# A change to a kernel

A Trainium2 kernel in raw Bass. Each change is traced through the code before it is run; then its result is given, and at the end why.

## The inputs

From the reference program:

~~~python
kernel_name = 'mk_gnn_resnorm_d1_gnn_r32_07c37c'
_drawn_inputs = setup_inputs
def setup_inputs(seed: int=0):
    np.random.seed(seed)
    _w = jnp.asarray
    def _rec_inputs():
        import jax
        import jax.numpy as jnp
        _gk = jax.random.key(seed)
        x = -0.000202 + 1 * jax.random.normal(jax.random.fold_in(_gk, 1), (50000, 128), jnp.float32)
        src = jax.random.randint(jax.random.fold_in(_gk, 2), (25000,), 0, 50000, jnp.int32)
        dst = jnp.minimum((50000 * jax.random.uniform(jax.random.fold_in(_gk, 3), (25000,)) ** 2.0).astype(jnp.int32), 49999)
        _o = jnp.argsort(dst, stable=True)
        src = src[_o]
        dst = dst[_o]
        return (x, src, dst)
    x, src, dst = _rec_inputs()
    def _L0_gnn_setup():
        import jax, jax.numpy as jnp
        import numpy as np
        N, E, D, H = (50000, 25000, 128, 4)
        DH = D // H
        BN_EPS = 1e-05
        key = jax.random.key(seed)
        ks = jax.random.split(key, 16)
        s = 0.02
        inp = {'x': jax.random.normal(ks[0], (N, D), dtype=jnp.float32), 'edge_index': jax.random.randint(ks[1], (2, E), 0, N, dtype=jnp.int64), 'Wk': jax.random.normal(ks[2], (D, D), dtype=jnp.float32) * s, 'bk': jnp.zeros((D,), jnp.float32), 'Wm': jax.random.normal(ks[3], (D, D), dtype=jnp.float32) * s, 'bm': jnp.zeros((D,), jnp.float32), 'Wq': jax.random.normal(ks[4], (D, D), dtype=jnp.float32) * s, 'bq': jnp.zeros((D,), jnp.float32), 'W1': jax.random.normal(ks[5], (D, D), dtype=jnp.float32) * s, 'b1': jnp.zeros((D,), jnp.float32), 'gamma': jnp.ones((D,), jnp.float32), 'beta': jnp.zeros((D,), jnp.float32), 'W2': jax.random.normal(ks[6], (D, D), dtype=jnp.float32) * s, 'b2': jnp.zeros((D,), jnp.float32)}
        return inp
    _L0_gnn_all = _L0_gnn_setup()
    _L0_gnn_in = {k: v for k, v in _L0_gnn_all.items() if k in ('Wk', 'bk', 'Wm', 'bm', 'Wq', 'bq', 'W1', 'b1', 'gamma', 'beta', 'W2', 'b2')}
    del _L0_gnn_all
    return {'x': x, 'src': src, 'dst': dst, 'L0_gnn_Wk': _L0_gnn_in['Wk'], 'L0_gnn_bk': _L0_gnn_in['bk'], 'L0_gnn_Wm': _L0_gnn_in['Wm'], 'L0_gnn_bm': _L0_gnn_in['bm'], 'L0_gnn_Wq': _L0_gnn_in['Wq'], 'L0_gnn_bq': _L0_gnn_in['bq'], 'L0_gnn_W1': _L0_gnn_in['W1'], 'L0_gnn_b1': _L0_gnn_in['b1'], 'L0_gnn_gamma': _L0_gnn_in['gamma'], 'L0_gnn_beta': _L0_gnn_in['beta'], 'L0_gnn_W2': _L0_gnn_in['W2'], 'L0_gnn_b2': _L0_gnn_in['b2']}
def setup_inputs(seed=0):
    import zlib
    import numpy as np
    out = dict(_drawn_inputs(seed))
    spreads = {'L0_gnn_bk': (0.0, 0.8),
     'L0_gnn_bm': (0.0, 0.1),
     'L0_gnn_bq': (0.0, 0.8),
     'L0_gnn_b1': (0.0, 0.8),
     'L0_gnn_gamma': (1.0, 0.547),
     'L0_gnn_beta': (0.0, 0.503),
     'L0_gnn_b2': (0.0, 0.1)}
    factors = {'L0_gnn_Wk': 8.0, 'L0_gnn_Wq': 8.0}
    for name, (base, spread) in spreads.items():
        noise = np.random.default_rng([zlib.crc32(name.encode()), seed]).standard_normal(out[name].shape)
        drawn = base * np.exp(spread * noise) if base else spread * noise
        out[name] = jnp.asarray(drawn.astype(out[name].dtype))
    for name, factor in factors.items():
        out[name] = (out[name] * factor).astype(out[name].dtype)
    return out
~~~

## The kernel

This version passes the check below. Parts that the changes do not touch are left out, as marked.

~~~python
import math
from contextlib import ExitStack
import concourse.bass as bass
from concourse import mybir
F32 = mybir.dt.float32
BF16 = mybir.dt.bfloat16
I32 = mybir.dt.int32
U16 = mybir.dt.uint16
ALU = mybir.AluOpType
ACT = mybir.ActivationFunctionType
AX = mybir.AxisListType
N = 50000
E = 25000
D = 128
H = 4
DH = D // H
EPS = 1e-5
P = 128
TILES = -(-E // P)
U = 7
GROUPS = TILES // U
GW = U * P
ROWS = TILES * P
SORT = 256
SR = TILES // 2
LP = E // SORT
CN = 14
CHUNK = P * CN
# ... lines 29 to 36 stand in the diff
EARLY = 19
PLACE = 17
SHADE = 24
EXTRA = {8: 24, 11: 25, 14: 26, 17: 27}
BLANK = 7
WIDE = SORT + P
ROOM = 8224
LOW = -1.0e30
SKIP = 100000
HALF = N // 2
assert CHUNKS == GROUPS
TAIL = 4
TURNS = [(min(c * CHUNK, N - CHUNK), CN) for c in range(CHUNKS - 1, 0, -1)] + [(P * TAIL, CN - TAIL), (0, TAIL)]
# ... lines 50 to 56 stand in the diff
    return sum(len(pieces(i)) for i in range(k))
def open_below(g):
    return min([TURNS[k][0] for k in range(DENSE_TURNS) if after(k) < GROUPS - 1 - g])
def build(nc, x, src, dst, Wk, bk, Wm, bm, Wq, bq, W1, b1, gamma, beta, W2, b2, y):
    ctx = ExitStack()
    with ctx:
        def sb(name, shape, dt=F32):
            return ctx.enter_context(nc.sbuf_tensor(name, shape, dt))
        def sem(name):
            return ctx.enter_context(nc.semaphore(name))
        z_d = nc.dram_tensor("z_d", [N, D], F32).ap()
        alpha_d = nc.dram_tensor("alpha_d", [ROWS, H], F32).ap()
        same_d = nc.dram_tensor("same_d", [P * SORT], BF16).ap()
        last_d = nc.dram_tensor("last_d", [P * SORT], BF16).ap()
        ident = sb("ident", [P, P])
# ... lines 72 to 74 left out
        sel = sb("sel", [3 * 32, GW], BF16)
# ... lines 76 to 86 left out
        big = sb("big", [P, ROWS])
# ... lines 88 to 92 left out
        rows = sb("rows", [P, 5, GW])
        ringA = sb("ringA", [P, 2, GW])
        ringB = sb("ringB", [P, 2, GW])
        zring = sb("zring", [P, 4, GW])
        flags = sb("flags", [P, 2, GW + 2], BF16)
        small = sb("small", [P, H])
        stage = sb("stage", [P, 2], I32)
        sc = sb("sc", [P, GROUPS * 32 + 4])
        gs = sb("gs", [P, H * TILES])
        sums = sb("sums", [P, 2, GROUPS])
# ... lines 103 to 109 left out
        lnst = sb("lnst", [P, 4, CN * 6])
        lnsm = sb("lnsm", [P, 4, 8, CN])
        rest_row = lnst[:, :, :].rearrange("p a n -> p (a n)")[0:1, 0:2 * D]
# ... lines 113 to 138 left out
        raw = area[:, 0:2 * SORT].bitcast(I32)
        turn = area[:, 2304:2304 + 5 * SORT].rearrange("p (k n) -> p k n", k=5)
        moved = area[:, 0:3 * WIDE].rearrange("p (a n) -> p a n", a=3)
        far = [area[:, (3 + i) * WIDE:(4 + i) * WIDE].bitcast(I32) for i in range(2)]
        going = area[:, 5 * WIDE:6 * WIDE].bitcast(I32)
        loose = area[:, 2304:2304 + 6 * SORT].rearrange("p (a n) -> p a n", a=6)
        seg, fwd, bwd = (area[:, i * (H + 1) * SORT:(i + 1) * (H + 1) * SORT] for i in range(3))
        both = room[:, 3 * (H + 1) * SORT:3 * (H + 1) * SORT + 4 * SORT]
        negs = key
        spots = t1[:, 0:4 * PT]
        xin = [room[:, i * CW:(i + 1) * CW] for i in range(4)]
        alpha_t = xin[3].bitcast(BF16)
        whole = sc[:, 0:GROUPS * 32].rearrange("p (g c) -> p g c", c=32)
        parts = xin[2][:, 0:3 * 16 * GROUPS].bitcast(BF16).rearrange("p (g a c) -> p g a c", a=3, c=32)
        late_flags = sc[:, :].bitcast(BF16)[:, 0:2 * (GW + 2)].rearrange("p (a n) -> p a n", a=2)
# ... lines 154 to 161 stand in the diff
        counted = sc[:, 2 * TILES:2 * TILES + 1]
        weight = gs[:, 0:2 * PT * H].rearrange("p (a t h) -> p a t h", a=2, h=H)
        score = gs[:, 2 * PT * H:4 * PT * H].rearrange("p (a h t) -> p a h t", a=2, h=H)
        PS = [ctx.enter_context(nc.psum_tensor(f"ps{i}", [P, 1024], F32)) for i in range(4)]
        turned_weights = [PS[n][0:96, 0:GW] for n in (0, 1, 3, 1)]
        first_z = [(PS[0][:, 512:512 + D], 0, 1), (PS[1][:, 0:3 * D], 1, 4), (PS[1][:, 512:512 + 3 * D], 4, U)]
        cells = [PS[2][:, 0:512], PS[2][:, 512:1024], PS[3][:, 0:512], PS[3][:, 512:1024]]
        pace = {n: sem(f"pace_{n}") for n in ("pool", "act", "dve", "pe")}
        lists_in, weights_in, biases_in = sem("lists_in"), sem("weights_in"), sem("biases_in")
        consts = sem("consts")
        consts2 = sem("consts2")
        raw_clear = sem("raw_clear")
        order_pe, order_dve = sem("order_pe"), sem("order_dve")
        dve_step, act_step, pool_step = sem("dve_step"), sem("act_step"), sem("pool_step")
        sorted_keys, shifted, marks, turned = sem("sorted_keys"), sem("shifted"), sem("marks"), sem("turned")
# ... lines 177 to 189 left out
        gen_ready, gen_in, gen_pe, gen_act, gen_dve, gen_done, gen_out = (
            sem(n) for n in ("gen_ready", "gen_in", "gen_pe", "gen_act", "gen_dve", "gen_done", "gen_out"))
        soft_pe, soft_dve, soft_act, soft_exp = (sem(n) for n in ("soft_pe", "soft_dve", "soft_act", "soft_exp"))
        weights_ready = sem("weights_ready")
        ones_made, ones_out = sem("ones_made"), sem("ones_out")
        a_out, a_all = sem("a_out"), sem("a_all")
        a_in = [sem(f"a_in{n}") for n in range(4)]
        f_in = [sem(f"f_in{h}") for h in range(4)]
        l_in = [sem(f"l_in{h}") for h in range(4)]
        ended_made, h_moved = sem("ended_made"), sem("h_moved")
        total_ready, total_made = sem("total_ready"), sem("total_made")
        rest_split = sem("rest_split")
        at_split, at_made, at_kept, spread, o_made = sem("at_split"), sem("at_made"), sem("at_kept"), sem("spread"), sem("o_made")
        run_sums = sem("run_sums")
        h_made, h_kept = sem("h_made"), sem("h_kept")
# ... lines 205 to 213 stand in the diff
        z_first = sem("z_first")
        e_relu, e_made, z_kept = sem("e_relu"), sem("e_made"), sem("z_kept")
        e_out = [sem(f"e_out{h}") for h in range(4)]
        def hold(eng, name, s, value):
            if isinstance(value, int):
                if value > 0:
                    eng.wait_ge(s, value)
            else:
                eng.wait_ge(s, value)
                eng.sem_inc(pace[name], 1)
        class Steps:
            def __init__(self, eng, name, s):
                self.eng, self.name, self.sem, self.n, self.local = eng, name, s, 0, 0
            def __call__(self, ins):
                ins.then_inc(self.sem, 1)
# ... lines 229 to 250 left out
        def group(t, g):
            return t[:, g * GW:(g + 1) * GW]
# ... lines 253 to 271 left out
        def split_weights(eng, step, whole, n):
            v, w = whole[:, n * U:(n + 1) * U, :], parts[:, n * U:(n + 1) * U, :, :]
# ... lines 274 to 284 left out
        def turn_nodes(t, k):
            first, n = TURNS[k]
            return t[first:first + P * n, :].rearrange("(p n) d -> p (n d)", p=P)
        block = ctx.enter_context(nc.Block())
        @block.sync
        def _(sp):
# ... lines 291 to 304 left out
            sp.dma_start(same_d.rearrange("(p n) -> p n", p=P), same16).then_inc(marks_out, 16)
            sp.dma_start(last_d.rearrange("(p n) -> p n", p=P), last16).then_inc(marks_out, 16)
            sp.wait_ge(marks_out, 32)
            def load_last(g):
                if g >= BLANK + 4:
                    sp.wait_ge(ended_made, g - 3 - BLANK)
                sp.dma_start(last[g % 4][:, :],
                             last_d[g * GW:g * GW + GW].partition_broadcast(P)).then_inc(l_in[g % 4], 16)
            def load_flags(g):
                if 4 <= g < BLANK + 4:
                    sp.wait_ge(h_kept, g - 3)
                if g >= BLANK + 4:
                    sp.wait_ge(run_sums, g - 3)
                sp.dma_start(flag[g % 4][:, 0:GW + 1],
                             same_d[g * GW:g * GW + GW + 1].partition_broadcast(P)).then_inc(f_in[g % 4], 16)
# ... lines 320 to 328 stand in the diff
                if c == CHUNKS - 1:
                    sp.wait_ge(zeroed, 16 * (CHUNKS - 1))
                sp.dma_start(nodes(z_d, c), zring[:, 0:2, :].rearrange("p a n -> p (a n)")).then_inc(zeroed, 16)
            sp.wait_ge(a_all, 1)
            for n in range(4):
                sp.dma_start(whole[:, n * U:(n + 1) * U, 0:U * H],
                             alpha_d.rearrange("(p g t) h -> p g (t h)", p=P, t=U)[:, n * U:(n + 1) * U, :])\
                  .then_inc(a_in[n], 16)
            sp.wait_ge(at_split, 1)
            sp.wait_ge(rest_split, 3)
            load_flags(2)
            load_flags(3)
            sp.wait_ge(at_made, 4)
            for g in range(BLANK, BLANK + 4):
                load_last(g)
            for g in range(4, GROUPS):
                load_flags(g)
                if g >= BLANK + 4:
                    load_last(g)
                if g in (14, 20):
                    load_x((g - 14) // 6)
            sp.wait_ge(spread, GROUPS)
# ... lines 351 to 376 stand in the diff
                    sp.wait_ge(e_out[h], 16 * U * (GROUPS // 4))
# ... lines 378 to 385 stand in the diff
            step = Steps(pool, "pool", pool_step)
            step(pool.memset(ident[:, :], 0.0))
            step(pool.memset(down[:, :], 0.0))
            step(pool.memset(up[:, :], 0.0))
            step(pool.memset(heads[:, :], 0.0))
            step(pool.memset(turn, 1.0))
            step(pool.memset(signs[:, :], 1.0))
            step(pool.memset(epsc[:, :], EPS))
            step(pool.iota(sign_i[:, 0:1], [[0, 1]], base=0, channel_multiplier=1))
            step.settle()
            for m, base in ((ident, 0), (down, 1), (up, -1)):
                step(pool.affine_select(out=m[:, :], in_=m[:, :], compare_op=ALU.not_equal, fill=1.0, base=base,
                                        pattern=[[-1, P]], channel_multiplier=1))
            step.settle()
            for h in range(H):
# ... lines 401 to 415 left out
            for g in range(GROUPS - 1):
                step(pool.memset(bound[:, g * U:(g + 1) * U], float(open_below(g))))
            step(pool.memset(bound[:, (GROUPS - 1) * U:TILES], float(N)))
            step(pool.memset(zring[:, 0:2, :], 0.0))
# ... lines 420 to 423 left out
            for q in range(3):
                own = sel[32 * q:32 * q + 32, :]
                step(pool.affine_select(out=own, in_=own, compare_op=ALU.is_ge, fill=0.0, base=0,
                                        pattern=[[1, GW]], channel_multiplier=-DH))
                step.settle()
                step(pool.affine_select(out=own, in_=own, compare_op=ALU.is_ge, fill=0.0, base=DH - 1,
                                        pattern=[[-1, GW]], channel_multiplier=DH))
# ... lines 431 to 434 left out
            def fetch(slot, table, t, done):
                for k in range(U):
                    pool.indirect_dma_start(out=rows[:, slot, k * D:(k + 1) * D], out_offset=None, in_=x[:, :],
                                            in_offset=column(table, t + k)).then_inc(done, 16)
            def fetch_messages(g):
# ... lines 440 to 444 left out
                fetch(slot_of(g), src_i, g * U, m_in[slot_of(g)])
# ... lines 446 to 451 left out
            with pool.If(many > 0):
                pool.wait_ge(gen_ready, 1)
                def pick(f):
# ... lines 455 to 457 left out
                    for a in range(2):
                        pool.indirect_dma_start(out=rows[:, 0, a * D:(a + 1) * D], out_offset=None, in_=x[:, :],
                                                in_offset=column(stage, a)).then_inc(gen_in, 16)
                step.loop(pool, 0, SORT, pick)
            step.n, step.local = before
            with pool.Else():
                for k in range(BLOCKS):
                    if k >= 2:
                        pool.wait_ge(p_turned, k - 1)
                    fetch(k % 2, pair_i[:, k % 3, :], (k // 3) * U, p_in[k % 2])
# ... lines 468 to 473 left out
            with pool.If(many > 0):
                def give(f):
# ... lines 476 to 480 left out
                    pool.indirect_dma_start(out=alpha_d[:, :], out_offset=column(stage, 0), in_=small[:, :],
                                            in_offset=None, bounds_check=ROWS - 2,
# ... lines 483 to 486 left out
            with pool.Else():
                for t in range(PT):
                    for a in range(2):
                        pool.indirect_dma_start(out=alpha_d[:, :], out_offset=column(back_i[:, a, :], t),
                                                in_=weight[:, a, t, :], in_offset=None, bounds_check=ROWS - 2,
# ... lines 492 to 499 left out
            for g in range(SHADE, GROUPS - 1):
                fetch_messages(g)
            left = GROUPS - 1
            pool.wait_ge(m_turned, slot_before(left) + 1)
            pool.wait_ge(zeroed, 16 * CHUNKS)
            for g in range(BLANK, GROUPS):
                pool.wait_ge(run_sums, g + 1)
                pool.wait_ge(l_in[g % 4], ((g - BLANK) // 4 + 1) * 16)
                if g >= BLANK + 2:
                    pool.wait_ge(h_made, g - 1)
                pool.tensor_tensor(ended[:, g % 2, :], ringB[:, g % 2, :], last[g % 4][:, :],
                                   ALU.mult).then_inc(ended_made, 1)
                k = g - BLANK
                if k < U:
                    pool.indirect_dma_start(out=rows[:, slot_of(left), k * D:(k + 1) * D], out_offset=None, in_=x[:, :],
                                            in_offset=column(src_i, left * U + k)).then_inc(m_in[slot_of(left)], 16)
            pool.wait_ge(zeroed, 16 * CHUNKS)
# ... lines 517 to 527 stand in the diff
            act.wait_ge(biases_in, 16 * 7)
            act.wait_ge(consts2, 1)
            def messages(g):
                p = g % 2
                act.wait_ge(m_turned, g + 1)
                if g >= 2:
                    act.wait_ge(m_made, g - 1)
                act.activation(ringA[:, p, :], PS[2 * p][:, 0:GW], ACT.Identity).then_inc(mx_kept, 1)
                act.dma_start(nodes(z_d, g), zring[:, 0:2, :].rearrange("p a n -> p (a n)")).then_inc(zeroed, 16)
                act.wait_ge(m_made, g + 1)
                act.activation(group(big, g), PS[2 * p + 1][:, 0:GW], ACT.Identity,
                               bias=bmc[:, 0:1]).then_inc(m_kept, 1)
            def extra_turned(g, at):
                act.wait_ge(m_turned, g + 1)
                act.activation(ringA[:, 0, :], PS[2 * (1 - at % 2) + 1][:, 0:GW], ACT.Identity).then_inc(mx_kept, 1)
            def extra_made(g, at):
                act.wait_ge(m_made, g + 1)
                act.activation(group(big, g), PS[2 * (1 - at % 2) + 1][:, 0:GW], ACT.Identity,
# ... lines 546 to 550 left out
            with act.If(many > 0):
                with act.Fori(0, SORT) as f:
                    hold(act, "act", gen_pe, 3 * f + 1)
                    act.activation(ringA[:, 0, 0:2 * D], PS[0][:, 0:2 * D], ACT.Identity).then_inc(gen_act, 1)
                act.wait_ge(soft_act, 1)
                act.activation(both[:, 0:H * SORT], both[:, 0:H * SORT], ACT.Exp).then_inc(soft_exp, 1)
            with act.Else():
                for k in range(BLOCKS):
# ... lines 559 to 562 left out
                    act.activation(ringA[:, p, :], PS[2 * p][:, 0:GW], ACT.Identity).then_inc(px_kept, 1)
                    if is_query(k):
# ... lines 565 to 568 left out
                        act.activation(zring[:, 2 + j % 2, :], PS[2 * p + 1][:, 0:GW], ACT.Identity,
# ... lines 570 to 575 left out
            def square(g):
                if g >= 2:
                    act.wait_ge(squares, g - 1)
                if g < BLANK:
                    act.wait_ge(h_kept, g + 1)
                    act.activation(zring[:, 2 + g % 2, :], group(big, g), ACT.Square,
                                   accum_out=sums[:, 1, g:g + 1]).then_inc(squares, 1)
                    return
                h = PS[2 * (g % 2) + 1][:, 0:GW]
                act.wait_ge(h_made, g + 1)
                act.activation(zring[:, 2 + g % 2, :], h, ACT.Square,
                               accum_out=sums[:, 1, g:g + 1]).then_inc(squares, 1)
                act.activation(group(big, g), h, ACT.Identity).then_inc(h_moved, 1)
            for n in range(4):
                act.wait_ge(at_made, n + 1)
                act.activation(alpha_t[0:96, n * GW:(n + 1) * GW], turned_weights[n], ACT.Identity)\
                   .then_inc(at_kept, 1)
            for g in range(GROUPS - 2):
# ... lines 594 to 598 left out
            late = act.value_load(late_i[0:1, 0:1], min_val=0, max_val=ROWS)
            def settle():
                square(GROUPS - 2)
                square(GROUPS - 1)
                act.wait_ge(bn_var, 1)
                act.activation(bn[:, 3:4], bn[:, 2:3], ACT.Sqrt, bias=epsc[:, 0:1]).then_inc(bn_sd, 1)
                act.wait_ge(bn_bias, 1)
                act.activation(bn[:, 8:9], bn[:, 7:8], ACT.Relu).then_inc(bn_rest, 1)
                act.wait_ge(zeroed, 16 * CHUNKS)
            def relu(s):
                if s >= 2:
                    act.wait_ge(e_made, s + 1)
                h = group(big, GROUPS - 1 - s)
                for a, b in ((0, D), (D, GW)) if s == 0 else ((0, GW),):
                    act.activation(ringA[:, s % 2, a:b], h[:, a:b], ACT.Relu, bias=bn[:, 7:8],
# ... lines 614 to 622 stand in the diff
                act.activation(lnsm[:, s % 4, 4, 0:n], lnsm[:, s % 4, 3, 0:n], ACT.Sqrt, scale=1.0 / D,
                               bias=epsc[:, 0:1]).then_inc(l_sd, 1)
            def normalise(s):
# ... lines 626 to 654 stand in the diff
            def two(view, w):
                return view.rearrange("p (n two s) -> p n two s", two=2, s=w)
            def exchange(a, b, w):
                ia, ib = two(a, w), two(b, w)
                step.settle()
                step(dve.tensor_tensor(ib[:, :, 0, :], ia[:, :, 0, :], ia[:, :, 1, :], ALU.min))
                step(dve.tensor_tensor(ib[:, :, 1, :], ia[:, :, 0, :], ia[:, :, 1, :], ALU.max))
                return b, a
            def mirror(a, b, w):
                ia, ib = two(a, w), two(b, w)
                step.settle()
                step(dve.tensor_tensor(ib[:, :, 0, :], ia[:, :, 0, :], ia[:, :, 1, ::-1], ALU.min))
                step(dve.tensor_tensor(ib[:, :, 1, :], ia[:, :, 0, ::-1], ia[:, :, 1, :], ALU.max))
                return b, a
            def sign(a, b, col):
# ... lines 670 to 769 left out
            step(dve.tensor_copy(identb[:, :], ident[:, :]))
# ... lines 771 to 830 left out
            step(dve.tensor_reduce(counted, ends[:, 0:TILES - U], AX.X, ALU.add))
# ... lines 832 to 1081 left out
            with dve.If(many > 0):
# ... lines 1083 to 1095 left out
                def take(f):
                    hold(dve, "dve", gen_pe, 3 * f + 2)
                    step(dve.tensor_scalar(ringB[:, 0, 0:D], PS[1][:, D:2 * D], bkc[:, 0:1], None, ALU.add))
                    step.settle()
                    dve.scalar_tensor_tensor(ringB[:, 0, D:2 * D], PS[1][:, 0:D], bqc[:, 0:1], ringB[:, 0, 0:D],
# ... lines 1101 to 1110 left out
            with dve.Else():
# ... lines 1112 to 1122 left out
                def scored(n):
# ... lines 1124 to 1126 left out
                    dve.tensor_copy(score[:, n % 2, :, j * U:(j + 1) * U],
                                    PS[2 * (b % 2) + 1][:, GW:GW + U * H].rearrange("p (t h) -> p h t", h=H))\
# ... lines 1129 to 1131 left out
                for n in range(2 * PG):
# ... lines 1133 to 1137 left out
                    dve.scalar_tensor_tensor(ringB[:, n % 2, :], PS[2 * (b % 2) + 1][:, 0:GW], bkc[:, 0:1],
                                             zring[:, 2 + (n // 2) % 2, :], ALU.add, ALU.mult).then_inc(qk_made, 1)
# ... lines 1140 to 1147 left out
            def weigh(g):
                out = PS[2 * (g % 2)][:, 0:GW]
                dve.wait_ge(spread, g + 1)
                dve.wait_ge(m_kept, g + 1)
                n = min(GW, E - g * GW)
                dve.scalar_tensor_tensor(out[:, 0:n], group(big, g)[:, 0:n], 1.0, out[:, 0:n], ALU.mult, ALU.mult,
                                         accum_out=sums[:, 0, g:g + 1]).then_inc(o_made, 1)
            def scan(g):
# ... lines 1156 to 1160 left out
                if 2 <= g < BLANK + 2:
                    dve.wait_ge(h_made, g - 1)
                if g >= BLANK + 2:
                    dve.wait_ge(ended_made, g - 1 - BLANK)
                dve.tensor_tensor_scan(ringB[:, r, :], flag[g % 4][:, 0:GW], PS[2 * r][:, 0:GW],
                                       ringB[:, 1 - r, GW - 1:GW] if g else 0.0,
                                       ALU.mult, ALU.add).then_inc(run_sums, 1)
            def keep(g):
                dve.wait_ge(h_made, g + 1)
                dve.scalar_tensor_tensor(group(big, g), flag[g % 4][:, 1:GW + 1], 0.0, PS[2 * (g % 2) + 1][:, 0:GW],
                                         ALU.is_equal, ALU.mult).then_inc(h_kept, 1)
            for i in range(GROUPS):
# ... lines 1173 to 1178 left out
            dve.wait_ge(o_made, GROUPS)
# ... lines 1180 to 1188 left out
            dve.wait_ge(squares, GROUPS)
            step(dve.tensor_reduce(bn[:, 1:2], sums[:, 1, :], AX.X, ALU.add))
            step.settle()
            step(dve.scalar_tensor_tensor(bn[:, 2:3], bn[:, 1:2], 1.0 / N, bn[:, 4:5], ALU.mult, ALU.add))
            step.settle()
            dve.sem_inc(bn_var, 1)
            dve.wait_ge(bn_sd, 1)
            step(dve.reciprocal(bn[:, 4:5], bn[:, 3:4]))
            step(dve.tensor_tensor(bn[:, 6:7], b1c[:, 0:1], bn[:, 6:7], ALU.subtract))
            step.settle()
            step(dve.tensor_tensor(bn[:, 5:6], bn[:, 4:5], gammac[:, 0:1], ALU.mult))
            step.settle()
            step(dve.scalar_tensor_tensor(bn[:, 7:8], bn[:, 6:7], bn[:, 5:6], betac[:, 0:1], ALU.mult, ALU.add))
            step.settle()
            dve.sem_inc(bn_bias, 1)
            dve.wait_ge(rest_made, 1)
            step(dve.tensor_copy(restw[:, :], PS[0][:, 0:D]))
            step.settle()
# ... lines 1207 to 1213 stand in the diff
            first_edges(0)
            step(dve.tensor_scalar(rest_row[:, 0:D], restw[0:1, :], -1.0, None, ALU.mult))
            step(dve.tensor_tensor(rest_row[:, D:2 * D], restw[0:1, :], b2r[0:1, :], ALU.add))
            step.settle()
            high16 = spare16[0:1, 0:2 * D]
            step(dve.tensor_copy(high16, rest_row))
            step.settle()
            step(dve.tensor_tensor(rest_row, rest_row, high16, ALU.subtract))
            step.settle()
            step(dve.tensor_copy(middle16, rest_row))
            step.settle()
            step(dve.tensor_tensor(low16, rest_row, middle16, ALU.subtract))
            step(dve.tensor_copy(spare16[32:33, 0:2 * D], middle16))
            step.settle()
            step(dve.tensor_copy(spare16[64:65, 0:2 * D], low16))
            step.settle()
            dve.sem_inc(rest_ready, 1)
            first_edges(1)
            first_edges(2)
# ... lines 1233 to 1242 stand in the diff
                if some:
                    step.settle()
                    step(dve.tensor_tensor(q[:, 0, :], st[:, :, 1], st[:, :, 4], ALU.add))
                    step(dve.tensor_tensor(q[:, 1, :], st[:, :, 1], st[:, :, 4], ALU.subtract))
                    step(dve.tensor_tensor(q[:, 2, :], st[:, :, 2], st[:, :, 5], ALU.add))
                    step.settle()
                    step(dve.tensor_tensor(q[:, 1, :], q[:, 1, :], q[:, 1, :], ALU.mult))
                    step.settle()
                    dve.scalar_tensor_tensor(q[:, 3, :], q[:, 1, :], D / 4.0, q[:, 2, :],
# ... lines 1252 to 1258 stand in the diff
                    dve.wait_ge(z_moved, i + 1)
                    dve.tensor_tensor(xin[h][:, a:b], xin[h][:, a:b], cells[i % 4][:, 0:b - a],
                                      ALU.add).then_inc(z_used, 1)
                if going_:
                    add(0)
                if some:
                    if s > 4:
                        dve.wait_ge(d_done, s - 4)
                    dve.wait_ge(l_sd, s)
                    step(dve.reciprocal(q[:, 5, :], q[:, 4, :]))
                    step.settle()
                    dve.scalar_tensor_tensor(q[:, 6, :], q[:, 0, :], -0.5, q[:, 5, :],
                                             ALU.mult, ALU.mult).then_inc(l_scale, 1)
                if going_:
# ... lines 1273 to 1279 stand in the diff
                dense_turn(s)
            step.settle()
        @block.tensor
        def _(pe):
            pe.wait_ge(consts, 1)
            def wide(out, w, data):
                pe.matmul(out[:, 0:512], w[:, :], data[:, 0:512], start=True, stop=True)
                return pe.matmul(out[:, 512:GW], w[:, :], data[:, 512:GW], start=True, stop=True)
            def flip(out, data):
                for k in range(U):
                    last = pe.transpose(out[:, k * P:(k + 1) * P], data[:, k * P:(k + 1) * P], ident[:, :])
                return last
            pe.wait_ge(order_pe, 1)
            pe.matmul(PS[0][:, 0:1], down[:, :], t2[:, SORT - 1:SORT], start=True, stop=True).then_inc(order_dve, 1)
            pe.wait_ge(order_pe, 2)
# ... lines 1295 to 1300 left out
            for m, t in enumerate((key, pay, t1)):
                for c in range(2):
                    last = pe.transpose(PS[m][:, c * P:(c + 1) * P], t[:, c * P:(c + 1) * P], ident[:, :])
# ... lines 1304 to 1309 left out
            def messages(g):
                p = g % 2
                pe.wait_ge(m_in[slot_of(g)], turn_in_slot(g) * 16 * U)
# ... lines 1313 to 1315 left out
                flip(PS[2 * p], rows[:, slot_of(g), :]).then_inc(m_turned, 1)
# ... lines 1317 to 1329 left out
            pe.transpose(PS[1][0:PT, 0:P], spots[:, 3 * PT:4 * PT], ident[:, :])
            pe.transpose(PS[1][0:PT, P:2 * P], spots[:, 2 * PT:3 * PT], ident[:, :]).then_inc(placed_pe, 1)
# ... lines 1332 to 1338 left out
            def cross(R, n, back):
                asked[0] += 1
                pe.wait_ge(soft_pe, asked[0])
                pe.transpose(PS[3][0:n, 0:R], pack[0:R, 0:n], ident[0:R, 0:R])
                pe.transpose(PS[3][0:n, P:P + R], pack[0:R, H:H + n], ident[0:R, 0:R]).then_inc(soft_dve, 1)
# ... lines 1344 to 1346 left out
                pe.transpose(PS[3][0:R, 512:512 + n], cscan[0:n, at:at + R], ident[0:n, 0:n]).then_inc(soft_dve, 1)
            with pe.If(many > 0):
                with pe.Fori(0, SORT) as f:
                    hold(pe, "pe", gen_in, 32 * f + 32)
                    pe.transpose(PS[0][:, 0:D], rows[:, 0, 0:D], ident[:, :])
                    pe.transpose(PS[0][:, D:2 * D], rows[:, 0, D:2 * D], ident[:, :]).then_inc(gen_pe, 1)
# ... lines 1353 to 1357 left out
                    pe.matmul(PS[2][:, 0:H], ringB[:, 0, D:2 * D], heads[:, :], start=True, stop=True)\
# ... lines 1359 to 1366 left out
            with pe.Else():
# ... lines 1368 to 1370 left out
                def score_heads(n):
# ... lines 1372 to 1375 left out
                    for k in range(U):
                        last = pe.matmul(PS[2 * (b % 2) + 1][:, GW + k * H:GW + (k + 1) * H],
                                         ringB[:, n % 2, k * P:(k + 1) * P], heads[:, :], start=True, stop=True)
                    last.then_inc(s_made, 1)
                for k in range(BLOCKS):
                    p = k % 2
                    pe.wait_ge(p_in[p], 16 * U * (k // 2 + 1))
                    if k >= 2:
                        pe.wait_ge(px_kept, k - 1)
                    flip(PS[2 * p], rows[:, p, :]).then_inc(p_turned, 1)
# ... lines 1386 to 1397 left out
                for a in range(2):
                    for h in range(H):
                        last = pe.transpose(PS[0][0:PT, (a * H + h) * P:(a * H + h + 1) * P], score[:, a, h, :],
                                            ident[:, :])
# ... lines 1402 to 1405 left out
                for a in range(2):
                    for h in range(H):
                        at = (a * H + h) * P
                        last = pe.transpose(PS[a][:, h * P:h * P + PT], both[0:PT, at:at + P], ident[0:PT, 0:PT])
# ... lines 1410 to 1413 left out
            def expand(g):
                p = g % 2
                pe.wait_ge(at_kept, g // U + 1)
                if g >= 2:
                    pe.wait_ge(run_sums, g - 1)
                for k in range(U):
# ... lines 1420 to 1422 left out
            def first_layer(g):
# ... lines 1424 to 1431 left out
                wide(PS[2 * p + 1], w1, ringB[:, p, :] if g < BLANK else ended[:, p, :]).then_inc(h_made, 1)
            def turn_weights(n):
# ... lines 1434 to 1439 left out
                for g in range(n * U, (n + 1) * U):
                    last = pe.matmul(turned_weights[n][:, (g - n * U) * P:(g - n * U + 1) * P],
# ... lines 1442 to 1444 left out
            def extra_turn(g, at):
                pe.wait_ge(m_in[slot_of(g)], turn_in_slot(g) * 16 * U)
                pe.wait_ge(m_made, g)
                kept_h(pe, at)
                flip(PS[2 * (1 - at % 2) + 1], rows[:, slot_of(g), :]).then_inc(m_turned, 1)
# ... lines 1450 to 1460 left out
            for i in range(GROUPS):
                if i + 2 < GROUPS:
# ... lines 1463 to 1471 left out
            def rests():
                pe.wait_ge(bn_rest, 1)
                pe.wait_ge(run_sums, GROUPS)
                pe.matmul(PS[0][:, 0:D], bn[:, 8:9].to_broadcast([P, P]), w2[:, :], start=True, stop=True)\
                  .then_inc(rest_made, 1)
            def first_edges():
                pe.wait_ge(squares, GROUPS)
# ... lines 1479 to 1484 left out
            def edges(s):
                pe.wait_ge(e_relu, s + 2)
                if s == 1:
                    pe.wait_ge(rest_ready, 1)
                    pe.wait_ge(z_first, len(first_z))
                if s >= 3:
                    pe.wait_ge(z_kept, s - 2)
                out = PS[s % 2]
                for a, b in ((0, 4), (4, U)):
                    pe.matmul(out[:, a * D:b * D].rearrange("p (n d) -> p n d", d=D), ones16,
                              less.unsqueeze(1).to_broadcast([96, b - a, D]), start=True, stop=False)
                    for k in range(a, b):
                        last = pe.matmul(out[:, k * D:(k + 1) * D], ringA[:, s % 2, k * P:(k + 1) * P], w2[:, :],
                                         start=False, stop=k == b - 1)
                last.then_inc(e_made, 1)
            def move(s):
                for j, (a, b) in enumerate(pieces(s)):
                    i = pieces_to(s) + j
                    if i >= 4:
                        pe.wait_ge(z_used, i - 3)
# ... lines 1505 to 1512 stand in the diff
                first_edges()
                for s in range(1, GROUPS):
                    edges(s)
                for s in range(DENSE_TURNS):
                    move(s)
# ... lines 1518 to 1528 stand in the diff
    import numpy as np
    import concourse.bacc as bacc
    from concourse.bass_utils import run_bass_kernel_spmd as run
    nc = bacc.Bacc("TRN2", target_bir_lowering=False, num_devices=1)
    arrays, args = {}, []
    for name in _NAMES:
        a = np.ascontiguousarray(inputs[name])
        arrays[f"in_{name}"] = a
        args.append(nc.dram_tensor(f"in_{name}", a.shape, mybir.dt.from_np(a.dtype), kind="ExternalInput").ap())
    y = nc.dram_tensor("y", (N, D), F32, kind="ExternalOutput").ap()
    build(nc, *args, y)
    return run(nc, [arrays], core_ids=[0]).results[0]["y"]
~~~

## The check

Each version is built for the chip and then run in the instruction-level simulator with its race detector on. The run must end, and the outputs must be finite and agree with the reference within bounds. A version can fail by a data race, a semaphore race, a deadlock, NaN or inf, wrong values, a read of memory that it has not written, or a refusal by the build. The simulator fills memory that was never written with NaN and refuses most reads of bytes that still belong to an earlier tile.

## Change 1, to the kernel above

~~~diff
--- before.py
+++ after.py
@@ -29,8 +29,7 @@
 CHUNKS = -(-N // CHUNK)
 OVER = CHUNKS * CHUNK - N
 CW = CN * D
-LAG = 2
-BEHIND = 3
+LEAD = 4
 PT = 42
 PG = PT // U
 BLOCKS = 3 * PG
@@ -50,7 +49,7 @@
 DENSE_TURNS = len(TURNS)
 FIRST = [0, 1, 4]
 def after(k):
-    return GROUPS - DENSE_TURNS + k if k >= DENSE_TURNS - 1 else min(k - k // 9 + k // 27, GROUPS - 1)
+    return k - min(k // 3, 4) + (2 if k == DENSE_TURNS - 2 else 3 if k == DENSE_TURNS - 1 else 0)
 def pieces(k):
     return [(a, min(a + 512, TURNS[k][1] * D)) for a in range(0, TURNS[k][1] * D, 512)]
 def pieces_to(k):
@@ -154,8 +153,9 @@
         flag = [flags[:, 0], flags[:, 1], late_flags[:, 0], late_flags[:, 1]]
         last = [xin[2][:, a * GW // 2:(a + 1) * GW // 2].bitcast(BF16) for a in (1, 2, 0, 3)]
         ended = zring[:, 0:2, :]
-        zin = [rows[:, 0:2, :].rearrange("p a n -> p (a n)"), rows[:, 2:4, :].rearrange("p a n -> p (a n)"),
-               ringB[:, :, :].rearrange("p a n -> p (a n)")]
+        pair = lambda t, a: t[:, a:a + 2, :].rearrange("p a n -> p (a n)")
+        zin = [pair(rows, 0), pair(rows, 2), pair(ringB, 0), pair(zring, 2)]
+        xin.append(pair(zring, 0))
         full_i = zring[:, 2, 0:3 * SORT].bitcast(I32).rearrange("p (n a) -> p n a", a=3)
         bound = sc[:, 0:TILES]
         ends = sc[:, TILES:2 * TILES]
@@ -205,9 +205,9 @@
         squares = sem("squares")
         bn_var, bn_sd, bn_bias, bn_rest = sem("bn_var"), sem("bn_sd"), sem("bn_bias"), sem("bn_rest")
         rest_made, rest_ready = sem("rest_made"), sem("rest_ready")
-        x_in = [sem(f"x_in{i}") for i in range(4)]
-        z_in = [sem(f"z_in{i}") for i in range(3)]
-        d_out = [sem(f"d_out{i}") for i in range(4)]
+        x_in = [sem(f"x_in{i}") for i in range(5)]
+        z_in = [sem(f"z_in{i}") for i in range(4)]
+        d_out = [sem(f"d_out{i}") for i in range(5)]
         l_var, l_sd, l_scale = (sem(f"l_{n}") for n in ("var", "sd", "scale"))
         z_moved, z_used = sem("z_moved"), sem("z_used")
         d_done = sem("d_done")
@@ -320,9 +320,9 @@
             load_flags(0)
             load_flags(1)
             def load_x(s):
-                if s >= 4:
-                    sp.wait_ge(d_out[s % 4], (s // 4) * 16)
-                sp.dma_start(xin[s % 4][:, 0:TURNS[s][1] * D], turn_nodes(x, s)).then_inc(x_in[s % 4], 16)
+                if s >= 5:
+                    sp.wait_ge(d_out[s % 5], (s // 5) * 16)
+                sp.dma_start(xin[s % 5][:, 0:TURNS[s][1] * D], turn_nodes(x, s)).then_inc(x_in[s % 5], 16)
             sp.wait_ge(consts2, 1)
             sp.wait_ge(weights_ready, 1)
             for c in range(SHADE, CHUNKS):
@@ -351,26 +351,21 @@
             load_x(3)
             sp.wait_ge(ended_made, GROUPS - BLANK)
             load_x(2)
+            sp.wait_ge(h_made, GROUPS)
+            load_x(4)
+            sp.wait_ge(squares, GROUPS)
             sp.wait_ge(late_ready, 1)
             late = sp.value_load(late_i[0:1, 0:1], min_val=0, max_val=ROWS)
             def load_z(s, last):
                 for b in range(max(0, last - 3), last + 1):
                     sp.wait_ge(e_out[b % 4], (b // 4 + 1) * 16 * U)
-                if s >= 3:
-                    sp.wait_ge(z_moved, pieces_to(s - 2))
-                sp.dma_start(zin[s % 3][:, 0:TURNS[s][1] * D], turn_nodes(z_d, s)).then_inc(z_in[s % 3], 16)
-            def store(s):
-                sp.wait_ge(d_done, s + 1)
-                if s == 1:
-                    sp.wait_ge(d_out[0], 16)
-                sp.dma_start(turn_nodes(y, s), xin[s % 4][:, 0:TURNS[s][1] * D]).then_inc(d_out[s % 4], 16)
+                if s >= 4:
+                    sp.wait_ge(z_moved, pieces_to(s - 3))
+                sp.dma_start(zin[s % 4][:, 0:TURNS[s][1] * D], turn_nodes(z_d, s)).then_inc(z_in[s % 4], 16)
             def work(together):
-                for s in range(DENSE_TURNS + LAG):
-                    if s < DENSE_TURNS:
-                        load_z(s, after(s) if together else GROUPS - 1)
-                    if s >= LAG:
-                        store(s - LAG)
-                    if 4 <= s + 1 < DENSE_TURNS:
+                for s in range(DENSE_TURNS):
+                    load_z(s, after(s) if together else GROUPS - 1)
+                    if 5 <= s + 1 < DENSE_TURNS:
                         load_x(s + 1)
             with sp.If(late > 0):
                 for h in range(4):
@@ -378,8 +373,9 @@
                 work(False)
             with sp.Else():
                 work(True)
+            for h in range(5):
+                sp.wait_ge(d_out[h], 16 * len(range(h, DENSE_TURNS, 5)))
             for h in range(4):
-                sp.wait_ge(d_out[h], 16 * len(range(h, DENSE_TURNS, 4)))
                 sp.wait_ge(e_out[h], 16 * U * (GROUPS // 4))
         @block.gpsimd
         def _(pool):
@@ -517,11 +513,13 @@
             for s in range(GROUPS):
                 if s:
                     pool.wait_ge(z_kept, s)
+                if s >= 4:
+                    pool.wait_ge(e_out[s % 4], (s // 4) * 16 * U)
                 for k in range(U):
                     if s == 0 and k in FIRST:
                         pool.wait_ge(z_first, FIRST.index(k) + 1)
                     pool.indirect_dma_start(out=z_d[:, :], out_offset=column(out_i, (GROUPS - 1 - s) * U + k),
-                                            in_=zring[:, s % 4, k * D:(k + 1) * D], in_offset=None,
+                                            in_=group(big, GROUPS - 1 - s)[:, k * D:(k + 1) * D], in_offset=None,
                                             bounds_check=N - 1, oob_is_err=False).then_inc(e_out[s % 4], 16)
         @block.scalar
         def _(act):
@@ -614,9 +612,7 @@
                                    scale=bn[:, 5:6]).then_inc(e_relu, 1)
             def keep_edges(s):
                 act.wait_ge(e_made, s + 3)
-                if s >= 4:
-                    act.wait_ge(e_out[s % 4], (s // 4) * 16 * U)
-                act.activation(zring[:, s % 4, :], PS[s % 2][:, 0:GW], ACT.Identity).then_inc(z_kept, 1)
+                act.activation(group(big, GROUPS - 1 - s), PS[s % 2][:, 0:GW], ACT.Identity).then_inc(z_kept, 1)
             def root(s):
                 n = TURNS[s][1]
                 act.wait_ge(l_var, s + 1)
@@ -626,29 +622,34 @@
                 p = s % 4
                 act.wait_ge(l_scale, s + 1)
                 for j in range(TURNS[s][1]):
-                    row = xin[p][:, j * D:(j + 1) * D]
+                    row = xin[s % 5][:, j * D:(j + 1) * D]
                     ins = act.activation(row, row, ACT.Identity, bias=lnsm[:, p, 6, j:j + 1],
                                          scale=lnsm[:, p, 5, j:j + 1])
                 ins.then_inc(d_done, 1)
-            def work(edge, dense):
-                if edge:
-                    relu(0)
-                for s in range(DENSE_TURNS + BEHIND + 1):
-                    k = s - BEHIND - 1
-                    if edge and s + 1 < GROUPS:
-                        relu(s + 1)
-                    if edge and 1 <= s < GROUPS:
-                        keep_edges(s)
-                    if dense and 0 <= k < DENSE_TURNS:
-                        root(k)
-                        normalise(k)
+                act.wait_ge(d_done, s + 1)
+                if s == 1:
+                    act.wait_ge(d_out[0], 16)
+                act.dma_start(turn_nodes(y, s), xin[s % 5][:, 0:TURNS[s][1] * D]).then_inc(d_out[s % 5], 16)
+            def edge(s):
+                if s + 1 < GROUPS:
+                    relu(s + 1)
+                if 1 <= s < GROUPS:
+                    keep_edges(s)
+            def work(together):
+                relu(0)
+                for s in range(LEAD if together else GROUPS):
+                    edge(s)
+                for k in range(DENSE_TURNS):
+                    root(k)
+                    if together:
+                        edge(k + LEAD)
+                    normalise(k)
             with act.If(late > 0):
                 settle()
-                work(True, False)
-                work(False, True)
+                work(False)
             with act.Else():
                 settle()
-                work(True, True)
+                work(True)
         @block.vector
         def _(dve):
             step = Steps(dve, "dve", dve_step)
@@ -1207,7 +1208,7 @@
             def first_edges(j):
                 out, a, b = first_z[j]
                 dve.wait_ge(e_made, j + 1)
-                dve.tensor_tensor(zring[:, 0, a * D:b * D].rearrange("p (n d) -> p n d", d=D),
+                dve.tensor_tensor(group(big, GROUPS - 1)[:, a * D:b * D].rearrange("p (n d) -> p n d", d=D),
                                   out.rearrange("p (n d) -> p n d", d=D),
                                   restw[:, :].unsqueeze(1).to_broadcast([P, b - a, D]),
                                   ALU.subtract).then_inc(z_first, 1)
@@ -1233,10 +1234,10 @@
             late = dve.value_load(late_i[0:1, 0:1], min_val=0, max_val=ROWS)
             def bn_rows(p, a, b):
                 for j in range(a, b):
-                    step(dve.bn_stats(lnst[:, p, 6 * j:6 * j + 6], xin[p][:, j * D:(j + 1) * D]))
+                    step(dve.bn_stats(lnst[:, p % 4, 6 * j:6 * j + 6], xin[p % 5][:, j * D:(j + 1) * D]))
             def dense_turn(s):
                 going_, some = s < DENSE_TURNS, s > 0
-                h, p = s % 4, (s - 1) % 4
+                h, p = s % 5, (s - 1) % 4
                 m = TURNS[s - 1][1] if some else 0
                 q = lnsm[:, p, :, 0:m]
                 st = lnst[:, p, 0:6 * m].rearrange("p (n s) -> p n s", s=6)
@@ -1252,7 +1253,7 @@
                                              ALU.mult, ALU.add).then_inc(l_var, 1)
                 if going_:
                     n = TURNS[s][1]
-                    dve.wait_ge(x_in[h], (s // 4 + 1) * 16)
+                    dve.wait_ge(x_in[h], (s // 5 + 1) * 16)
                 def add(j):
                     a, b = pieces(s)[j]
                     i = pieces_to(s) + j
@@ -1273,7 +1274,7 @@
                     for j in range(1, len(pieces(s))):
                         add(j)
                     dve.wait_ge(z_used, pieces_to(s + 1))
-                    bn_rows(h, 0, n)
+                    bn_rows(s, 0, n)
             with dve.If(late > 0):
                 dve.wait_ge(e_out[(GROUPS - 1) % 4], 16 * U * (GROUPS // 4))
             for s in range(DENSE_TURNS + 1):
@@ -1505,8 +1506,8 @@
                     pe.matmul(cells[i % 4][:, 0:b - a].rearrange("p (n d) -> p n d", d=D), ones16,
                               more.unsqueeze(1).to_broadcast([96, (b - a) // D, D]), start=True, stop=False)
                     if j == 0:
-                        pe.wait_ge(z_in[s % 3], (s // 3 + 1) * 16)
-                    pe.matmul(cells[i % 4][:, 0:b - a], ident[:, :], zin[s % 3][:, a:b], start=False,
+                        pe.wait_ge(z_in[s % 4], (s // 4 + 1) * 16)
+                    pe.matmul(cells[i % 4][:, 0:b - a], ident[:, :], zin[s % 4][:, a:b], start=False,
                               stop=True).then_inc(z_moved, 1)
             with pe.If(late > 0):
                 rests()
@@ -1518,11 +1519,12 @@
             with pe.Else():
                 rests()
                 first_edges()
-                for s in range(1, DENSE_TURNS + BEHIND):
-                    if s < GROUPS:
-                        edges(s)
-                    if s >= BEHIND:
-                        move(s - BEHIND)
+                for s in range(1, LEAD + 1):
+                    edges(s)
+                for k in range(DENSE_TURNS):
+                    move(k)
+                    if k + LEAD + 1 < GROUPS:
+                        edges(k + LEAD + 1)
 _NAMES = ["x", "src", "dst", "L0_gnn_Wk", "L0_gnn_bk", "L0_gnn_Wm", "L0_gnn_bm", "L0_gnn_Wq", "L0_gnn_bq",
           "L0_gnn_W1", "L0_gnn_b1", "L0_gnn_gamma", "L0_gnn_beta", "L0_gnn_W2", "L0_gnn_b2"]
 def kernel(**inputs):
~~~

### Trace

1. The diff in order, without judgement.
   - `LAG` and `BEHIND` become `LEAD = 4`.
   - `after(k)` changes, and with it `bound` through `open_below`.
   - `zin` goes from 3 to 4 slots; the fourth is `zring[:, 2:4]`. `xin` gains a fifth slot, `zring[:, 0:2]`.
   - `x_in` and `d_out` grow to 5 semaphores, `z_in` to 4.
   - SP: `load_x` works modulo 5; waits on `h_made` and `squares` are added; `load_z` works modulo 4; `store` is removed; the final waits change.
   - Pool: the edge scatter reads `group(big, GROUPS - 1 - s)` and gains an `e_out` wait.
   - Act: `keep_edges` writes `big`; `normalise` stores to `y`; `work` is reordered.
   - DVE: `first_edges` writes `big`; xin indices are modulo 5, lnst indices modulo 4.
   - PE: `z_in` and `zin` modulo 4, and a new order of `move` and `edges`.

2. Constants. TILES = 196, GROUPS = 28, GW = 896, CHUNKS = 28, DENSE_TURNS = 29. A full turn is 14*128 = 1792 columns, which equals 2*GW, so both zring pairs fit. TURNS[0] starts at 48208, TURNS[1] at 46592, TURNS[26] at 1792, TURNS[27] = (512, 10), TURNS[28] = (0, 4). The new `after` gives 0,1,2,2,3,4,4,5,... then 22 at k=26, 25 at k=27 and 27 at k=28. It is monotone and ends on the last edge group.

3. Can a scatter hit z_d rows already loaded? `open_below(g)` takes the minimum start over turns with `after(k) < 27 - g`, so it follows the new schedule. With dst = 50000*u², s=1 reaches about 46820 against 48208; s=12 about 16440 against 21504. s=23 (g=4) reaches about 1606 against 1792, and s=26 about 257 against 512. These suggest `late` is 0; where it is not, `work(False)` and `load_z(s, GROUPS - 1)` order everything. Either branch must be sound.

4. Scatter completion. `load_z` waits only for the last four groups. Are older ones done? Pool now has `pool.wait_ge(e_out[s % 4], (s // 4) * 16 * U)` before issuing s, so group s-4 has its full 112 increments first. That replaces the wait deleted from `keep_edges`, and increments of two groups on one semaphore cannot mix.

5. Does `keep_edges(s)` overwrite `big` while it is needed? It writes group 27-s after `e_made >= s + 3`. That comes from `edges(s)`, which waited `e_relu >= s + 2`, so `relu(s)` has finished reading the group. Pool reads it after `z_kept >= s`. Nobody rewrites that group, hence the missing slot-reuse wait is harmless.

6. `first_edges(j)` on DVE writes columns 0:D, D:4D, 4D:7D of group 27. `relu(0)` reads 0:D and then D:GW. The first write waits for `e_made >= 1`; it touches only 0:D, disjoint from the second relu piece. The later writes wait for `e_made` 2 and 3, whose matmuls consume ringA columns from the second piece. PE's own `e_relu` waits there are left out. Pool's `z_first` waits cover k=0, 1 and 4.

7. xin[4] on `zring[:, 0:2]`. Earlier users are Pool's `memset`, the zeroing DMAs and `ended`. Pool waited `zeroed >= 16*CHUNKS` before writing `ended`; PE's `wide` read it and raised `h_made`. `sp.wait_ge(h_made, GROUPS)` precedes `load_x(4)`. The former writers (`keep_edges`, `first_edges`) have both moved to `big`. Closed.

8. zin[3] on `zring[:, 2:4]`. The last writers are `square(26)` and `square(27)`, each raising `squares` on completion; SP waits for 28 before any `load_z`. Neither square depends on a later SP instruction, so this wait adds no cycle.

9. Slot reuse. `load_z(4)` waits `z_moved >= pieces_to(1)` = 4, all of move(0); `load_z(28)` waits for turns 0..24. `load_x(5)` waits `d_out[0] >= 16`; `load_x(28)` waits `d_out[3] >= 80`, which is stores 3,8,13,18,23. DVE waits x_in[s%5] at (s//5+1)*16. Final waits: 6,6,6,6,5 stores, sum 29. Every count agrees.

10. Store on Act. `act.wait_ge(d_done, s + 1)` precedes the DMA, so the activation results have landed before it is issued. Turns 0 and 1 overlap in y rows 48208..48383; `if s == 1: act.wait_ge(d_out[0], 16)` keeps the stores apart, matching the full-count rule in the Trainium skill's "DMA: Bandwidth & Descriptors".

11. Statistics slots. `bn_rows(s, 0, n)` uses lnst `s % 4` and xin `s % 5`; the next turn reads lnst with `(s - 1) % 4`. `normalise` uses lnsm `s % 4`. DVE rewrites q[:,5] and q[:,6] of turn s-1 after `d_done >= s-4`, meaning turn s-5 in that slot is normalised. At s=5 that is turn 0. Good.

12. Deadlock, start. Act: relu(0), relu(1), relu(2), keep(1), relu(3), keep(2), relu(4), keep(3), root(0). PE: edges(1..4), move(0), edges(5). edges(4) needs e_relu 6 (relu(4), issued) and z_kept 2. relu(4) needs e_made 5, i.e. edges(2). move(0) needs load_z(0), which needs only scatter 0. root(0) then gets `l_var` from DVE's dense_turn(1) before its `add(0)`.

13. Deadlock, middle. normalise(k) needs `l_scale`, after DVE's `add(0)` of turn k+1, hence move(k+1), behind edges(k+5). That needs e_relu k+7, from relu(k+5), and z_kept k+3; both sit in `edge(k + LEAD)` or earlier, before normalise(k). The placement between `root` and `normalise` closes this cycle. load_z(k+1) needs scatters through after(k+1) <= k+1, already kept. SP's load_x(s+1) blocks on store(s-4), which needs load_z(s-3), issued earlier.

14. End. Edge calls cover s=0..27 on Act; beyond that both conditions are false. PE runs edges 5..27 for k=0..22. In the late branch Act runs all 28 edges first and PE runs all edges and then moves, as paired.

15. PSUM. edges uses PS[0]/PS[1]; `z_kept >= s - 2` frees the target. Cells lie in PS[2]/PS[3] with `z_used >= i - 3`. The first move follows edges(4), whose e_relu comes after the Act copy raising `h_moved` from PS[3], Act being strict FIFO. No bank is newly shared.

16. Unseen definitions such as `restw`, `less`, `more` could alias zring. `less` and `more` outlive the former zring overwrites, so they cannot. For `restw` the printed lines do not show its place, and it is not counted as a fault.

17. Weighing. No fault follows from the printed lines. The riskiest new access is `load_x(4)` into `zring[:, 0:2]`, closed by `sp.wait_ge(h_made, GROUPS)`; next is the Act/PE interleave, closed by `edge(k + LEAD)` standing before `normalise(k)`. The forecast is that this version passes.

Verdict before the run: it passes the check (chance of passing: 85 in 100).

### Result

The version passed the check.

## Why change 1 passed

A near version failed with a semaphore race:

~~~text
SemaphoreRace: Pool (I-2387) increments semaphore 223:e_out3 from 112 to 128 and is not ordered after SP (I-441)'s wait for it >= 112, which can be met by Pool (I-2299) (incremented it to 16), Pool (I-2302) (incremented it to 32), Pool (I-2305) (incremented it to 48), Pool (I-2308) (incremented it to 64), Pool (I-2311) (incremented it to 80), Pool (I-2314) (incremented it to 96), Pool (I-2317) (incremented it to 112) and also by Pool (I-2302) (incremented it to 32), Pool (I-2305) (incremented it to 48), Pool (I-2308) (incremented it to 64), Pool (I-2311) (incremented it to 80), Pool (I-2314) (incremented it to 96), Pool (I-2317) (incremented it to 112) and this update: on hardware the wait m [cut]
~~~

From that version to this one:

~~~diff
--- before.py
+++ after.py
@@ -514,4 +514,6 @@
                 if s:
                     pool.wait_ge(z_kept, s)
+                if s >= 4:
+                    pool.wait_ge(e_out[s % 4], (s // 4) * 16 * U)
                 for k in range(U):
                     if s == 0 and k in FIRST:
~~~

The riskiest spot is the scatter's completion count. In `load_z`, SP waits `e_out[b % 4]` for `(b // 4 + 1) * 16 * U`, which is 112 for b = 3. Groups 3 and 7 both increment `e_out3`. The old `keep_edges` waited for the previous group on that semaphore before raising `z_kept`, so Pool could not issue group 7 until group 3 had all its increments. This change deletes that wait, because `big` needs no slot reuse.

The added `pool.wait_ge(e_out[s % 4], (s // 4) * 16 * U)` restores the order: at s = 7 it demands 112 before any scatter of group 7 is issued. The near version lacks only this wait and its `if s >= 4:`. Its message says the step from 112 to 128, which fits group 7's first scatter, is not ordered after SP's wait for 112, and that the wait can be met by group 3's seven increments or by six of them plus that update.

The deciding rule is in the message. The Trainium skill's "DMA: Bandwidth & Descriptors" agrees: two DMAs in flight on one semaphore can pass a wait before the earlier one has landed, so `load_z` could read stale `z_d` rows. Whether the near version reads stale rows on a chip is not run.

The longer schedule stays free of a cycle because `edge(k + LEAD)` stands before `normalise(k)`.

The trace in hindsight. The forecast was right. Step 4 decided it: Pool's new wait gives group s-4 its full 112 increments before group s is issued, so "increments of two groups on one semaphore cannot mix", which is what the near version's message shows missing. Step 13 closed the other real risk, the Act and PE order.

Step 16 rested on definitions that are left out: it inferred where `less` and `more` lie and left `restw` open. Step 6 left PE's `e_relu` waits unseen. The pass settles these doubts for the simulator only.

To carry over. When a change moves a DMA's source to a buffer that needs no slot reuse and drops the reuse wait, check whether that wait also kept a later DMA's increments off a semaphore until the increments that another engine's wait counts had all arrived.
